# A change to a kernel

A Trainium2 kernel in raw Bass for eight cores. Each change is traced through the code before it is run; then its result is given, and at the end why.

## The inputs

From the reference program:

~~~python
kernel_name = 'mk_seq_preln_d1_jaxref_1024_6810e4'
def setup_inputs(seed: int = 0):
    np.random.seed(seed)
    _w = jnp.asarray
    def _L0_attn_setup():
        import jax, jax.numpy as jnp
        import numpy as np
        D_MODEL = 1024
        N_HEAD = 16
        HEAD_DIM = D_MODEL // N_HEAD
        LN_EPS = 1e-05
        def _split_heads(y, B, T):
            return y.reshape(B, T, N_HEAD, HEAD_DIM).transpose(1, 0, 2, 3)
        def _layernorm(y, gamma, beta):
            mu = jnp.mean(y, axis=-1, keepdims=True)
            var = jnp.mean(jnp.square(y - mu), axis=-1, keepdims=True)
            return (y - mu) * jax.lax.rsqrt(var + LN_EPS) * gamma + beta
        key = jax.random.key(seed)
        ks = jax.random.split(key, 8)
        B, T = (2, 2048)
        s = 1.0 / np.sqrt(D_MODEL)
        x = jax.random.normal(ks[0], (B, T, D_MODEL), dtype=jnp.float32)
        Wq = jax.random.uniform(ks[1], (D_MODEL, D_MODEL), jnp.float32, -s, s)
        Wk = jax.random.uniform(ks[2], (D_MODEL, D_MODEL), jnp.float32, -s, s)
        Wv = jax.random.uniform(ks[3], (D_MODEL, D_MODEL), jnp.float32, -s, s)
        Wg = jax.random.uniform(ks[4], (D_MODEL, D_MODEL), jnp.float32, -s, s)
        Wo = jax.random.uniform(ks[5], (D_MODEL, D_MODEL), jnp.float32, -s, s)
        gamma = jnp.ones((D_MODEL,), jnp.float32)
        beta = jnp.zeros((D_MODEL,), jnp.float32)
        return {'x': x, 'Wq': Wq, 'Wk': Wk, 'Wv': Wv, 'Wg': Wg, 'Wo': Wo, 'gamma': gamma, 'beta': beta}
    _L0_attn_in = _L0_attn_setup()
    def _L0_ffn_setup():
        import jax, jax.numpy as jnp
        import numpy as np
        DIM = 1024
        HIDDEN = 3072
        SCALE = 1.0 / 127.0
        def _dequant(w_int, dtype):
            return w_int.astype(dtype) * jnp.asarray(SCALE, dtype)
        key = jax.random.key(seed)
        k_x, k_g, k_u, k_d = jax.random.split(key, 4)
        x = jax.random.normal(k_x, (4, 2048, DIM), dtype=jnp.float32)
        w_gate = jax.random.randint(k_g, (HIDDEN, DIM), -127, 128, dtype=jnp.int32)
        w_up = jax.random.randint(k_u, (HIDDEN, DIM), -127, 128, dtype=jnp.int32)
        w_down = jax.random.randint(k_d, (DIM, HIDDEN), -127, 128, dtype=jnp.int32)
        return {'x': x, 'w_gate': w_gate, 'w_up': w_up, 'w_down': w_down}
    _L0_ffn_in = _L0_ffn_setup()
    _d = {
        "L0_attn_x": _L0_attn_in["x"],
        "L0_attn_Wq": _L0_attn_in["Wq"],
        "L0_attn_Wk": _L0_attn_in["Wk"],
        "L0_attn_Wv": _L0_attn_in["Wv"],
        "L0_attn_Wg": _L0_attn_in["Wg"],
        "L0_attn_Wo": _L0_attn_in["Wo"],
        "L0_attn_gamma": _L0_attn_in["gamma"],
        "L0_attn_beta": _L0_attn_in["beta"],
        "L0_ffn_w_gate": _L0_ffn_in["w_gate"],
        "L0_ffn_w_up": _L0_ffn_in["w_up"],
        "L0_ffn_w_down": _L0_ffn_in["w_down"],
    }
    _x0 = _d["L0_attn_x"]
    _d["L0_attn_x"] = jax.random.normal(jax.random.fold_in(jax.random.key(seed), 1), (1, 16384, 1024), dtype=_x0.dtype)
    del _x0
    return _d
~~~

## The kernel

This version passes the check below.

~~~python
import numpy as np
import concourse.bass as bass
import concourse.mybir as mybir
from concourse.bass_utils import run_bass_kernel_spmd
F32 = mybir.dt.float32
BF16 = mybir.dt.bfloat16
I32 = mybir.dt.int32
AF = mybir.ActivationFunctionType
ALU = mybir.AluOpType
NCORES = 8
D = 1024
C = 64
TILE = 128
T_OWN = 2048
WU = 256
T_ALL = T_OWN + WU
HID = 3072
NHC = HID // TILE
SCL = 1.0 / 127.0
EPS = 1e-5
NW = 18
NT = [2, 4, 4, 4, 4]
TB = [0, 2, 6, 10, 14]
NG = 5
V_RING = 7
NS = 6
NKT = 2
F_EARLY = 6
def group_of(w):
    return 0 if w < 2 else 1 + (w - 2) // 4
def place(w):
    return w if w < 2 else (w - 2) % 4
def projections(g):
    a, n = TB[g], NT[g]
    out = []
    for i in range(n):
        for hf in range(2):
            out += [("G", a + i, hf), ("V", a + i, hf)]
            if i:
                out.append(("L", a + i - 1, hf))
    out += [("L", a + n - 1, 0), ("L", a + n - 1, 1), ("ec", g)]
    out += [("K", g, p) for p in range(8)]
    if g:
        out += [("Q", g, p) for p in range(8)]
    return out
def hidden_order():
    early = [(hc, t4) for h3 in range(0, F_EARLY, 3) for t4 in range(2) for hc in range(h3, h3 + 3)]
    early += [(hc, 2) for hc in range(F_EARLY)]
    late = [(hc, 3) for hc in range(F_EARLY)]
    rest = [(hc, t4) for hc in range(F_EARLY, NHC) for t4 in range(4)]
    return early, late, rest
def order():
    out = []
    tiles = ("G", "V", "K", "Q", "F", "KT")
    def take(queue, n):
        got = []
        while queue and n:
            got.append(queue.pop(0))
            n -= got[-1][0] in tiles
        while queue and queue[0][0] not in tiles and not n:
            got.append(queue.pop(0))
        return got
    p0, p1 = projections(0), projections(1)
    k0 = [u for u in p0 if u[0] == "K"]
    out += [("ln1", 0), ("ln1", 1), ("warm", 30), ("n1", 0), ("T", 0, 0), ("T", 0, 1)]
    out += [("n1", 1), ("T", 1, 0), ("T", 1, 1), ("G4",), ("ln1", 2), ("ln1", 3)]
    late = []
    for w in range(NS):
        for hf in range(2):
            out.append(("G", w, hf))
            late.append(("L", w, hf))
            if len(late) > 2:
                out.append(late.pop(0))
                if out[-1] == ("L", 1, 1):
                    out.append(("ec", 0))
            if w >= 4:
                out += k0[:2]
                k0 = k0[2:]
        if w + 2 < NS:
            out.append(("n1", w + 2))
            if w + 4 < NS:
                out.append(("ln1", w + 4))
            out += [("T", w + 2, 0), ("T", w + 2, 1)]
    out += late + [("ec", 1)]
    out += [u for u in p1 if u[0] == "K"]
    out += [("KT", 0, 0), ("KT", 0, 1), ("KT", 1, 0), ("KT", 1, 1)]
    out += [u for u in p0 if u[0] == "V"]
    rest = [u for u in p1 if u[0] == "Q"]
    out += [("A", 0), ("kt", 2)] + take(rest, 1) + [("ln1", 6), ("n1", 6)] + take(rest, 1)
    out += [("A", 1), ("kt", 3)] + take(rest, 1) + [("ln1", 7), ("n1", 7)] + take(rest, 1)
    out += [("V", 2, 0), ("V", 2, 1), ("vs", 2), ("wo",), ("xr", 2), ("xr", 3)]
    rest += [u for u in p1 if u[0] == "V" and u[1] != 2]
    for j in range(8):
        out += take(rest, 1) + [("wm", j)] + take(rest, j % 4 == 3)
        if j in (2, 5):
            w = 8 + j // 3
            out += [("ln1", w), ("n1", w)]
    out += rest
    early, late, last = hidden_order()
    weights = {12: (0, 1), 13: (2,), 14: (3, 4), 15: (5,)}
    rows = {12: (0, 1, 2, 3), 13: (4, 5), 14: (6, 7), 15: (8, 9)}
    for g in range(1, NG):
        if g + 1 < NG:
            queue = projections(g + 1)
            counts = [(2, 2, 2, 1, 1)] * 4
        else:
            queue = [("F", hc, t4, k) for hc, t4 in early for k in "gu"]
            counts = [(3, 4, 0, 0, 0)] * 4
        for i in range(4):
            w = TB[g] + i
            n = counts[i]
            out.append(("A", w))
            out += [("wgu", hc) for hc in weights.get(w, ())]
            out += take(queue, n[0])
            out.append(("B", w))
            if w + 2 < NW and i != 2:
                out.append(("kt", w + 2))
            out += [("x2t", r) for r in rows.get(w, ())]
            out += take(queue, n[1])
            out.append(("ry", w))
            if w + 8 < NW:
                out.append(("ln1", w + 8))
            out += take(queue, n[2])
            if w + 8 < NW:
                out.append(("n1", w + 8))
            out.append(("C", w))
            out += take(queue, n[3])
            out.append(("ln2", w))
            out += take(queue, n[4])
            out.append(("n2", w))
            if w + 2 < NW and i == 2:
                out.append(("kt", w + 2))
            if w + 2 < NW:
                out.append(("xr", w + 2))
        out += queue
    out += [("F", hc, t4, k) for hc, t4 in late for k in "gu"]
    for i, (hc, t4) in enumerate(last):
        if t4 == 0:
            out.append(("wgu", hc))
        out += [("F", hc, t4, "g"), ("F", hc, t4, "u")]
        if t4 == 2 and hc % 2 == 0 and 3 <= hc // 2 < 11:
            out.append(("wd", hc // 2 - 3))
    out += [("rs", 0), ("rs", 1)]
    for ts in range(16):
        out += [("D", ts, 0), ("D", ts, 1)]
        if ts + 2 < 16:
            out.append(("rs", ts + 2))
    return out
class Own:
    def __init__(self, sem):
        self.n = {}
        self.last = (sem, 0)
    def saw(self, sem):
        self.n[sem.name] = self.n.get(sem.name, 0) + 1
        self.last = (sem, self.n[sem.name])
def build_program():
    nc = bass.Bass("TRN2", target_bir_lowering=False)
    xs = nc.dram_tensor("xs", [T_ALL, D], F32, kind="ExternalInput")
    wqT = nc.dram_tensor("wqT", [D, D], F32, kind="ExternalInput")
    wkT = nc.dram_tensor("wkT", [D, D], F32, kind="ExternalInput")
    wvT = nc.dram_tensor("wvT", [D, D], F32, kind="ExternalInput")
    wgT = nc.dram_tensor("wgT", [D, D], F32, kind="ExternalInput")
    woT = nc.dram_tensor("woT", [D, D], F32, kind="ExternalInput")
    gamT = nc.dram_tensor("gamT", [TILE, 8], F32, kind="ExternalInput")
    betT = nc.dram_tensor("betT", [TILE, 8], F32, kind="ExternalInput")
    wgi = nc.dram_tensor("wgi", [D, HID], I32, kind="ExternalInput")
    wui = nc.dram_tensor("wui", [D, HID], I32, kind="ExternalInput")
    wdi = nc.dram_tensor("wdi", [HID, D], I32, kind="ExternalInput")
    out = nc.dram_tensor("out", [T_OWN, D], F32, kind="ExternalOutput")
    x2d = nc.dram_tensor("x2d", [T_OWN, D], F32)
    a2d = nc.dram_tensor("a2d", [10 * TILE, D], BF16)
    tri = np.triu(np.ones((C, C), np.float32))
    maskt = nc.inline_tensor(np.tile(tri, (2, 8)), "mask_rep")
    tri2 = np.kron(np.eye(2, dtype=np.float32), tri)
    squares = [np.eye(TILE, dtype=np.float32), tri2, np.ones((TILE, TILE), np.float32)]
    sqt = nc.inline_tensor(np.concatenate(squares, 1), "squares")
    KB = 1024
    BASE = 16512
    def at(name, cols, dtype, kb):
        return nc.alloc_sbuf_tensor_at(name, [TILE, cols], dtype, offset=int(BASE + kb * KB))
    s_wg = at("s_wg", 8 * D, BF16, 0)
    s_wk = at("s_wk", 8 * D, BF16, 16)
    s_wq = at("s_wq", 8 * D, BF16, 32)
    s_wv = at("s_wv", 8 * D, BF16, 48)
    s_wo = at("s_wo", 8 * D, BF16, 64)
    s_xT = [at(f"s_xT{i}", 4096, BF16, 80 + 8 * i) for i in range(2)]
    s_q = [at(f"s_q{i}", 4096, BF16, 96 + 8 * i) for i in range(2)]
    s_k = [at(f"s_k{i}", 4096, BF16, 112 + 8 * i) for i in range(2)]
    s_V = [at(f"s_V{i}", D, BF16, 128 + 2 * i) for i in range(V_RING)]
    s_VS = [at(f"s_VS{i}", D, BF16, 142 + 2 * i) for i in range(2)]
    s_km = [at(f"s_km{i}", D, BF16, 146 + 2 * i) for i in range(2)]
    s_x = [at(f"s_x{i}", D, F32, 150 + 4 * i) for i in range(2)]
    s_xn = [at(f"s_xn{i}", D, BF16, 158 + 2 * i) for i in range(2)]
    s_e = [at(f"s_e{i}", 512, F32, 162 + 2 * i) for i in range(2)]
    s_S = [at(f"s_S{i}", 512, BF16, 166 + i) for i in range(4)]
    s_P = [at(f"s_P{i}", D, BF16, 170 + 2 * i) for i in range(2)]
    s_y = at("s_y", D, BF16, 174)
    s_yT = at("s_yT", D, BF16, 176)
    s_h = [at(f"s_h{i}", 512, BF16, 180 + i) for i in range(3)]
    s_ht = at("s_ht", 512, F32, 183)
    s_xr = [at(f"s_xr{i}", D, F32, 185 + 4 * i) for i in range(2)]
    s_a2 = [at(f"s_a2{i}", D, BF16, 193 + 2 * i) for i in range(2)]
    s_mask = at("s_mask", 512, BF16, 197)
    s_bw = at("s_bw", D, BF16, 198)
    s_ec = [at(f"s_ec{i}", 64, F32, 200 + 0.25 * i) for i in range(2)]
    s_c = at("s_c", 3 * TILE, BF16, 202.25)
    c_id, c_tri, c_ones = s_c[:, 0:TILE], s_c[:, TILE:2 * TILE], s_c[:, 2 * TILE:3 * TILE]
    c_one = s_c[:, 2 * TILE:2 * TILE + 1]
    s_eps = at("s_eps", 1, F32, 202)
    s_gam = at("s_gam", 8, F32, 201)
    s_bet = at("s_bet", 8, F32, 201.0625)
    s_st = [at(f"s_st{i}", 32, F32, 201.125 + 0.125 * i) for i in range(6)]
    s_gb = at("s_gb", D, BF16, 170)
    s_bb = at("s_bb", D, BF16, 172)
    s_xs = [s_x[0], s_x[1], s_xr[0], s_xr[1], at("s_xs4", D, F32, 170), at("s_xs5", D, F32, 174)]
    s_x2T = [at(f"s_x2T{i}", 4096, BF16, kb) for i, kb in enumerate((0, 8, 48, 56))]
    s_wgu = [at(f"s_wgu{i}", 2048, BF16, kb) for i, kb in enumerate((16, 20, 24, 28, 162, 158))]
    hff_kb = [32, 36, 40, 44, 88, 92]
    hff_kb += [kb for kb in range(64, 144, 4) if kb not in hff_kb]
    s_hff = [at(f"s_hff{i}", 2048, BF16, hff_kb[i]) for i in range(NHC)]
    s_wd = at("s_wd", NHC * D, BF16, 144)
    s_x2 = [at(f"s_x2{i}", D, F32, 192 + 4 * i) for i in range(2)]
    s_act = [at(f"s_act{i}", 512, F32, 203 + 2 * i) for i in range(2)]
    p_ring = [nc.alloc_psum_tensor(f"p_r{i}", [TILE, 512], F32) for i in range(4)]
    p_b = [nc.alloc_psum_tensor(f"p_b{i}", [TILE, 512], F32) for i in range(2)]
    p_s = [nc.alloc_psum_tensor(f"p_s{i}", [TILE, 512], F32) for i in range(2)]
    S = nc.alloc_semaphore
    w_in = {n: S(f"w_{n}") for n in ("wg0", "wg1", "wk", "wv", "wq", "wo", "sq", "c")}
    x_in = [S(f"x_in{i}") for i in range(NS)]
    xt_in = [S(f"xt_in{i}") for i in range(8)]
    yt_in = S("yt_in")
    kt_in = [S(f"kt_in{i}") for i in range(2)]
    xr_in = [S(f"xr_in{i}") for i in range(2)]
    x2_out = [S(f"x2_out{i}") for i in range(2)]
    a2_out = [S(f"a2_out{i}") for i in range(2)]
    x2t_in = [S(f"x2t_in{i}") for i in range(3)]
    x2s_in = [S(f"x2s_in{i}") for i in range(2)]
    wgu_in = [S(f"wgu_in{i}") for i in range(6)]
    wd_in = S("wd_in")
    rs_in = [S(f"rs_in{i}") for i in range(2)]
    o_out = [S(f"o_out{i}") for i in range(2)]
    pe_g, pe_l, pe_v, pe_k, pe_q = S("pe_g"), S("pe_l"), S("pe_v"), S("pe_k"), S("pe_q")
    pe_wo, pe_qk, pe_st, pe_y = S("pe_wo"), S("pe_qk"), S("pe_st"), S("pe_y")
    pe_t, pe_kt = S("pe_t"), S("pe_kt")
    pe_o, pe_f, pe_d = S("pe_o"), S("pe_f"), S("pe_d")
    a_e, a_S, a_E, a_v, a_y, a_si = S("a_e"), S("a_S"), S("a_E"), S("a_v"), S("a_y"), S("a_si")
    a_r1 = S("a_r1")
    a_xn, a_a2, a_m, a_ry = S("a_xn"), S("a_a2"), S("a_m"), S("a_ry")
    v_m, v_s1, v_k, v_q, v_ec = S("v_m"), S("v_s1"), S("v_k"), S("v_q"), S("v_ec")
    v_bw, v_wo, v_mask, v_add, v_h = S("v_bw"), S("v_wo"), S("v_mask"), S("v_add"), S("v_h")
    v_xn, v_t, v_km = S("v_xn"), S("v_t"), S("v_km")
    v_yv = S("v_yv")
    v_ys, v_o, v_s2, v_hff, v_res = S("v_ys"), S("v_o"), S("v_s2"), S("v_hff"), S("v_res")
    g_vs, g_xb, g_gb = S("g_vs"), S("g_xb"), S("g_gb")
    steps = order()
    RING = {"T": 1, "KT": 1, "G": 1, "L": 1, "V": 1, "K": 1, "Q": 1, "F": 1, "D": 1, "C": 2, "wo": 4}
    p_ring = p_ring + p_b + p_s
    bank = {}
    n_ring = 0
    n_banks = 8
    for st in steps:
        if st == ("A", 0):
            n_ring, n_banks = 0, 4
        for i in range(RING.get(st[0], 0)):
            if st[0] == "wo" and i >= 2:
                bank[(*st, i)] = 2 + i
            else:
                bank[(*st, i)] = n_ring % n_banks
                n_ring += 1
    f_at = {}
    for st in steps:
        if st[0] == "F" and st[3] == "g":
            f_at[st[1:3]] = len(f_at)
    n_of = {}
    for st in steps:
        if st[0] == "G":
            n_of[st[1:]] = len(n_of)
    sums = [st[1:] for st in steps if st[0] == "L"]
    assert sums == list(n_of)
    def decays(g):
        return 1 + max(n_of[(TB[g] + i, hf)] for i in range(NT[g]) for hf in range(2))
    def real(w):
        return w - 2
    def turned(w):
        g, wl = group_of(w), place(w)
        return xt_in[4 * (g % 2) + wl], 16 * (g // 2)
    def st_of(w):
        return s_st[w if w < NS else w % 2]
    def wgu_of(hc):
        return (4 + hc, 1) if hc < 2 else ((hc - 2) % 4, (hc - 2) // 4 + 1)
    def rows_of(w):
        if w < NS:
            return s_xs[w], x_in[w], 16
        return s_x[w % 2], x_in[w % 2], 16 * ((w - NS) // 2 + 2)
    def attention_over(e):
        e.wait_ge(pe_o, 32)
        e.wait_ge(a_a2, 16)
        e.wait_ge(x2_out[0], 16 * 8)
        e.wait_ge(x2_out[1], 16 * 8)
        e.wait_ge(x2s_in[0], 16 * 3)
        e.wait_ge(x2s_in[1], 16 * 3)
    def tensor_program(t):
        busy = [None] * 8
        def ring(key):
            b = bank[key]
            if busy[b] is not None:
                t.wait_ge(*busy[b])
            return b
        def gates(w, hf, b, j0, j1):
            g, wl = group_of(w), place(w)
            for j in range(j0, j1):
                mm = t.matmul(p_ring[b][:], s_xT[g % 2][:, 512 * j + TILE * wl:512 * j + TILE * (wl + 1)],
                              s_wg[:, D * j + 512 * hf:D * j + 512 * (hf + 1)],
                              start=(j == 0), stop=(j == 7))
            return mm
        for st in steps:
            kind = st[0]
            if kind == "warm":
                t.wait_ge(v_m, 1)
                for _ in range(st[1]):
                    t.matmul(p_ring[7][:], s_h[0][:, 0:TILE], s_h[0][:], start=True, stop=True)
            elif kind == "G4":
                t.wait_ge(w_in["wg0"], 16)
                t.wait_ge(v_t, 4)
                for w in range(2):
                    for hf in range(2):
                        gates(w, hf, ring(("G", w, hf, 0)), 0, 4)
            elif kind == "T":
                w, hf = st[1:]
                if w == 0 and hf == 0:
                    t.wait_ge(w_in["sq"], 16)
                t.wait_ge(v_xn, w + 1)
                b = ring((*st, 0))
                for q in range(4):
                    mm = t.matmul(p_ring[b][:, TILE * q:TILE * (q + 1)],
                                  s_xn[w % 2][:, 512 * hf + TILE * q:512 * hf + TILE * (q + 1)],
                                  c_id, start=True, stop=True)
                mm.then_inc(pe_t, 1)
                busy[b] = (v_t, 2 * w + hf + 1)
            elif kind == "KT":
                w, hf = st[1:]
                g, wl = group_of(w), place(w)
                t.wait_ge(v_k, 8 * (g + 1))
                b = ring((*st, 0))
                for q in range(4):
                    at_k = 1024 * wl + 512 * hf + TILE * q
                    mm = t.matmul(p_ring[b][:, TILE * q:TILE * (q + 1)], s_k[g % 2][:, at_k:at_k + TILE],
                                  c_id, start=True, stop=True)
                mm.then_inc(pe_kt, 1)
                busy[b] = (v_km, 2 * w + hf + 1)
            elif kind == "G":
                w, hf = st[1:]
                g, wl = group_of(w), place(w)
                if w < 2:
                    t.wait_ge(w_in["wg1"], 16)
                    b = bank[(*st, 0)]
                else:
                    if w < NS:
                        t.wait_ge(v_t, 2 * (w + 1))
                    else:
                        t.wait_ge(*turned(w))
                    b = ring((*st, 0))
                mm = gates(w, hf, b, 4 if w < 2 else 0, 8)
                mm.then_inc(pe_g, 1)
                busy[b] = (a_e, n_of[(w, hf)] + 1)
            elif kind == "L":
                w, hf = st[1:]
                n = n_of[(w, hf)]
                t.wait_ge(a_S, n + 1)
                b = ring((*st, 0))
                for q in range(4):
                    mm = t.matmul(p_ring[b][:, TILE * q:TILE * (q + 1)],
                                  s_S[n % 4][:, TILE * q:TILE * (q + 1)], c_tri, start=True, stop=True)
                mm.then_inc(pe_l, 1)
                busy[b] = (a_E, 2 * (n + 1))
            elif kind == "V":
                w, hf = st[1:]
                g, wl = group_of(w), place(w)
                if w == 0 and hf == 0:
                    t.wait_ge(w_in["wv"], 16)
                b = ring((*st, 0))
                for j in range(8):
                    mm = t.matmul(p_ring[b][:], s_xT[g % 2][:, 512 * j + TILE * wl:512 * j + TILE * (wl + 1)],
                                  s_wv[:, D * j + 512 * hf:D * j + 512 * (hf + 1)],
                                  start=(j == 0), stop=(j == 7))
                mm.then_inc(pe_v, 1)
                busy[b] = (a_v, 2 * w + hf + 1)
            elif kind in ("K", "Q"):
                g, p = st[1:]
                n = NT[g] * TILE
                s_w, name = (s_wk, "wk") if kind == "K" else (s_wq, "wq")
                if p == 0 and g == (0 if kind == "K" else 1):
                    t.wait_ge(w_in[name], 16)
                b = ring((*st, 0))
                for j in range(8):
                    mm = t.matmul(p_ring[b][:, 0:n], s_w[:, D * j + TILE * p:D * j + TILE * (p + 1)],
                                  s_xT[g % 2][:, 512 * j:512 * j + n],
                                  start=(j == 0), stop=(j == 7))
                if kind == "K":
                    mm.then_inc(pe_k, 1)
                    busy[b] = (v_k, 8 * g + p + 1)
                else:
                    mm.then_inc(pe_q, 1)
                    busy[b] = (v_q, 8 * (g - 1) + p + 1)
            elif kind == "wo":
                t.wait_ge(w_in["wo"], 16)
                t.wait_ge(g_gb, 2)
                for i in range(4):
                    hf = i % 2
                    lhs = s_bb if i < 2 else s_gb
                    b = ring((*st, i))
                    for j in range(8):
                        mm = t.matmul(p_ring[b][:], lhs[:, TILE * j:TILE * (j + 1)],
                                      s_wo[:, D * j + 512 * hf:D * j + 512 * (hf + 1)],
                                      start=(j == 0), stop=(j == 7))
                    mm.then_inc(pe_wo, 1)
                    busy[b] = (v_bw, i + 1) if i < 2 else (v_wo, 14 + i - 1)
            elif kind == "A":
                w = st[1]
                g, wl, r = group_of(w), place(w), w - 2
                if w >= 2:
                    t.wait_ge(v_k, 8 * (g + 1))
                    t.wait_ge(v_q, 8 * g)
                    for par in range(2):
                        if r:
                            t.wait_ge(a_y, 2 * (r - 1) + par + 1)
                            t.wait_ge(v_ys, 2 * (r - 1) + par + 1)
                        else:
                            t.wait_ge(*busy[4 + par])
                        for h in range(16):
                            hp, p = h % 2, h // 2
                            rows = slice(64 * hp, 64 * (hp + 1))
                            at_c = 512 * p + TILE * wl + C * par
                            at_k = 1024 * wl + TILE * p + C * par
                            mm = t.matmul(p_b[par][rows, C * p:C * (p + 1)],
                                          s_k[g % 2][rows, at_k:at_k + C],
                                          s_q[g % 2][rows, at_c:at_c + C], start=True, stop=True)
                        mm.then_inc(pe_qk, 1)
                if w < NKT:
                    t.wait_ge(v_km, 2 * (w + 1))
                else:
                    t.wait_ge(kt_in[w % 2], 16 * (w // 2 - NKT // 2 + 1))
                t.wait_ge(a_v, 2 * (w + 1))
                for par in range(2):
                    if w:
                        t.wait_ge(v_add, 2 * (w - 1) + par + 1)
                    elif busy[6 + par] is not None:
                        t.wait_ge(*busy[6 + par])
                    rows = slice(C * par, C * (par + 1))
                    for h in range(16):
                        hp, p = h % 2, h // 2
                        mm = t.matmul(p_s[par][64 * hp:64 * (hp + 1), C * p:C * (p + 1)],
                                      s_km[w % 2][rows, 64 * h:64 * (h + 1)],
                                      s_V[w % V_RING][rows, 64 * h:64 * (h + 1)], start=True, stop=True)
                    mm.then_inc(pe_st, 1)
            elif kind == "B":
                w = st[1]
                g, wl, r = group_of(w), place(w), w - 2
                t.wait_ge(g_vs, 2 * (r + 1))
                t.wait_ge(v_mask, 2 * (r + 1))
                t.wait_ge(v_h, 2 * w + 1)
                for p in range(8):
                    for hp, par in ((0, 0), (1, 1), (0, 1), (1, 0)):
                        h = 2 * p + hp
                        rows = slice(64 * hp, 64 * (hp + 1))
                        out_ap = p_b[hp][64 * par:64 * (par + 1), C * p:C * (p + 1)]
                        s_v = s_V[w % V_RING] if hp == par else s_VS[w % 2]
                        t.matmul(out_ap, s_P[w % 2][rows, 512 * par + C * p:512 * par + C * (p + 1)],
                                 s_v[rows, 64 * h:64 * (h + 1)], start=True, stop=False)
                        at_c = 512 * p + TILE * wl + C * par
                        mm = t.matmul(out_ap, s_q[g % 2][rows, at_c:at_c + C],
                                      s_h[(2 * w + par) % 3][rows, 64 * p:64 * (p + 1)],
                                      start=False, stop=True)
                mm.then_inc(pe_y, 1)
            elif kind == "C":
                w = st[1]
                r = w - 2
                t.wait_ge(yt_in, 16 * (r + 1))
                if r == 0:
                    t.wait_ge(v_wo, 16)
                for hf in range(2):
                    b = ring((*st, hf))
                    for j in range(8):
                        mm = t.matmul(p_ring[b][:], s_yT[:, TILE * j:TILE * (j + 1)],
                                      s_wo[:, D * j + 512 * hf:D * j + 512 * (hf + 1)],
                                      start=(j == 0), stop=(j == 7))
                    mm.then_inc(pe_o, 1)
                    busy[b] = (v_o, 2 * r + hf + 1)
            elif kind == "F":
                hc, t4, what = st[1:]
                i = f_at[(hc, t4)]
                if what == "g" and t4 in (0, 3):
                    slot, n = wgu_of(hc)
                    t.wait_ge(wgu_in[slot], 32 * n)
                if what == "g" and hc == 0:
                    if t4 < 3:
                        t.wait_ge(x2t_in[t4], 64 if t4 < 2 else 32)
                    if t4 >= 2:
                        t.wait_ge(x2s_in[0], 16 if t4 == 2 else 48)
                        t.wait_ge(x2s_in[1], 16 if t4 == 2 else 48)
                b = ring((*st, 0))
                at_w = 0 if what == "g" else D
                for j in range(8):
                    mm = t.matmul(p_ring[b][:], s_wgu[wgu_of(hc)[0]][:, at_w + TILE * j:at_w + TILE * (j + 1)],
                                  s_x2T[t4][:, 512 * j:512 * (j + 1)],
                                  start=(j == 0), stop=(j == 7))
                mm.then_inc(pe_f, 1)
                busy[b] = (a_si, i + 1) if what == "g" else (v_hff, i + 1)
            elif kind == "D":
                ts, hf = st[1:]
                if ts == 0 and hf == 0:
                    t.wait_ge(wd_in, 16 * 8)
                    t.wait_ge(v_hff, 4 * NHC)
                b = ring((*st, 0))
                for hc in range(NHC):
                    mm = t.matmul(p_ring[b][:], s_hff[hc][:, TILE * ts:TILE * (ts + 1)],
                                  s_wd[:, D * hc + 512 * hf:D * hc + 512 * (hf + 1)],
                                  start=(hc == 0), stop=(hc == NHC - 1))
                mm.then_inc(pe_d, 1)
                busy[b] = (v_res, 2 * ts + hf + 1)
    def vector_program(v):
        own = Own(v_m)
        def moments(src, st, sem):
            for hf in range(2):
                v.bn_stats(st[:, 6 * hf:6 * hf + 6], src[:, 512 * hf:512 * (hf + 1)]).then_inc(v_m, 1)
                own.saw(v_m)
            v.wait_ge(*own.last)
            v.bn_aggr(st[:, 12:14], st[:, 0:12]).then_inc(v_m, 1)
            own.saw(v_m)
            v.wait_ge(*own.last)
            v.tensor_scalar(st[:, 15:16], st[:, 12:13], -1.0, None, ALU.mult).then_inc(sem, 1)
            own.saw(sem)
        v.memset(s_h[0][:], 0.0).then_inc(v_m, 1)
        own.saw(v_m)
        v.memset(s_eps[:], EPS).then_inc(v_m, 1)
        own.saw(v_m)
        for st in steps:
            kind = st[0]
            if kind == "ln1":
                w = st[1]
                x, sem, n = rows_of(w)
                v.wait_ge(sem, n)
                if w >= NS:
                    v.wait_ge(*((v_xn, w - NS + 1) if w < NS + 2 else (a_xn, w - NS - 1)))
                moments(x, st_of(w), v_s1)
            elif kind == "n1" and st[1] < NS:
                w = st[1]
                sm = s_st[w]
                v.wait_ge(a_r1, w + 1)
                if w >= 2:
                    v.wait_ge(pe_t, 2 * (w - 1))
                v.tensor_scalar(s_xn[w % 2][:], s_xs[w][:], sm[:, 12:13], sm[:, 14:15],
                                ALU.subtract, ALU.mult).then_inc(v_xn, 1)
                own.saw(v_xn)
            elif kind == "T":
                w, hf = st[1:]
                g, wl = group_of(w), place(w)
                v.wait_ge(pe_t, 2 * w + hf + 1)
                v.tensor_copy(
                    s_xT[g % 2][:].rearrange("p (j q c) -> p j q c", j=8, q=4)[:, 4 * hf:4 * hf + 4, wl, :],
                    p_ring[bank[(*st, 0)]][:].rearrange("p (j c) -> p j c", j=4)).then_inc(v_t, 1)
                own.saw(v_t)
            elif kind == "KT":
                w, hf = st[1:]
                v.wait_ge(pe_kt, 2 * w + hf + 1)
                if w >= 2:
                    v.wait_ge(pe_st, 2 * (w - 1))
                v.tensor_copy(s_km[w % 2][:, 512 * hf:512 * (hf + 1)],
                              p_ring[bank[(*st, 0)]][:]).then_inc(v_km, 1)
                own.saw(v_km)
            elif kind == "ec":
                g = st[1]
                n = NT[g]
                v.wait_ge(a_E, 2 * decays(g))
                v.tensor_copy(
                    s_ec[g % 2][:, 0:16 * n].rearrange("p (c q) -> p c q", q=8),
                    s_q[g % 2][:].rearrange("p (q c o) -> p c q o", q=8, o=C)[:, 0:2 * n, :, C - 1]).then_inc(v_ec, 1)
                own.saw(v_ec)
            elif kind in ("K", "Q"):
                g, p = st[1:]
                n = NT[g] * TILE
                b = bank[(*st, 0)]
                if kind == "K":
                    buf = s_k[g % 2]
                    v.wait_ge(pe_k, 8 * g + p + 1)
                    if p == 0:
                        v.wait_ge(a_E, 2 * decays(g))
                    part = buf[:].rearrange("p (w q t) -> p w q t", q=8, t=TILE)[:, 0:NT[g], p, :]
                    v.tensor_tensor(part, p_ring[b][:, 0:n].rearrange("p (w t) -> p w t", t=TILE),
                                    part, ALU.mult).then_inc(v_k, 1)
                    own.saw(v_k)
                else:
                    buf = s_q[g % 2]
                    v.wait_ge(pe_q, 8 * (g - 1) + p + 1)
                    if p == 0:
                        v.wait_ge(v_ec, g + 1)
                    v.tensor_tensor(buf[:, 512 * p:512 * p + n], p_ring[b][:, 0:n],
                                    buf[:, 512 * p:512 * p + n], ALU.mult).then_inc(v_q, 1)
                    own.saw(v_q)
            elif kind == "wo":
                for hf in range(2):
                    v.wait_ge(pe_wo, hf + 1)
                    v.tensor_copy(s_bw[:, 512 * hf:512 * (hf + 1)],
                                  p_ring[bank[(*st, hf)]][:]).then_inc(v_bw, 1)
                    own.saw(v_bw)
            elif kind == "wm":
                j = st[1]
                for hf in range(2):
                    v.wait_ge(pe_wo, 3 + hf)
                    part = s_wo[:, D * j + 512 * hf:D * j + 512 * (hf + 1)]
                    v.scalar_tensor_tensor(part, part, s_gam[:, j:j + 1], p_ring[bank[("wo", 2 + hf)]][:],
                                           ALU.mult, ALU.subtract).then_inc(v_wo, 1)
                    own.saw(v_wo)
            elif kind == "A":
                w = st[1]
                g, wl, r = group_of(w), place(w), w - 2
                if w >= 2:
                    for par in range(2):
                        v.wait_ge(pe_qk, 2 * r + par + 1)
                        v.tensor_tensor(s_P[w % 2][:, 512 * par:512 * (par + 1)], p_b[par][:],
                                        s_mask[:], ALU.mult).then_inc(v_mask, 1)
                        own.saw(v_mask)
                for par in range(2):
                    ci = 2 * w + par
                    v.wait_ge(pe_st, ci + 1)
                    v.wait_ge(*((v_h, ci) if ci else own.last))
                    v.tensor_tensor(s_ht[:], p_s[par][:], s_h[ci % 3][:], ALU.add).then_inc(v_add, 1)
                    own.saw(v_add)
                    v.wait_ge(*own.last)
                    e0 = 8 * (2 * wl + par)
                    v.tensor_tensor(
                        s_h[(ci + 1) % 3][:].rearrange("p (q o) -> p q o", o=C),
                        s_ht[:].rearrange("p (q o) -> p q o", o=C),
                        s_ec[g % 2][:, e0:e0 + 8].unsqueeze(2).broadcast_to([TILE, 8, C]),
                        ALU.mult).then_inc(v_h, 1)
                    own.saw(v_h)
            elif kind == "B":
                w = st[1]
                r = w - 2
                sm = s_st[2 + w % 2]
                if r >= 2:
                    v.wait_ge(v_o, 2 * (r - 1))
                for hf in range(2):
                    v.wait_ge(a_y, 2 * r + hf + 1)
                    v.bn_stats(sm[:, 6 * hf:6 * hf + 6], p_b[hf][:]).then_inc(v_ys, 1)
                    own.saw(v_ys)
                v.wait_ge(*own.last)
                v.bn_aggr(sm[:, 12:14], sm[:, 0:12]).then_inc(v_yv, 1)
                own.saw(v_yv)
            elif kind == "C":
                w = st[1]
                r = w - 2
                sm = s_st[2 + w % 2]
                v.wait_ge(a_ry, r + 1)
                v.wait_ge(g_xb, r + 1)
                for hf in range(2):
                    v.wait_ge(pe_o, 2 * r + hf + 1)
                    half = s_xr[w % 2][:, 512 * hf:512 * (hf + 1)]
                    v.scalar_tensor_tensor(half, p_ring[bank[(*st, hf)]][:], sm[:, 14:15], half,
                                           ALU.mult, ALU.add).then_inc(v_o, 1)
                    own.saw(v_o)
            elif kind == "ln2":
                w = st[1]
                r = w - 2
                v.wait_ge(v_o, 2 * (r + 1))
                if r >= 2:
                    v.wait_ge(a_a2, r - 1)
                moments(s_xr[w % 2], s_st[4 + w % 2], v_s2)
            elif kind == "F" and st[3] == "u":
                hc, t4 = st[1:3]
                i = f_at[(hc, t4)]
                v.wait_ge(pe_f, 2 * (i + 1))
                v.wait_ge(a_si, i + 1)
                if hc == F_EARLY and t4 == 0:
                    attention_over(v)
                v.scalar_tensor_tensor(s_hff[hc][:, 512 * t4:512 * (t4 + 1)], p_ring[bank[(*st, 0)]][:],
                                       SCL * SCL, s_act[i % 2][:], ALU.mult, ALU.mult).then_inc(v_hff, 1)
                own.saw(v_hff)
            elif kind == "D":
                ts, hf = st[1:]
                v.wait_ge(pe_d, 2 * ts + hf + 1)
                v.wait_ge(rs_in[ts % 2], 16 * (ts // 2 + 1))
                half = s_x2[ts % 2][:, 512 * hf:512 * (hf + 1)]
                v.tensor_tensor(half, p_ring[bank[(*st, 0)]][:], half, ALU.add).then_inc(v_res, 1)
                own.saw(v_res)
    def scalar_program(s):
        own = Own(a_m)
        def roots(sm, sem):
            s.activation(sm[:, 16:17], sm[:, 13:14], AF.Ln, bias=s_eps[:]).then_inc(a_m, 1)
            own.saw(a_m)
            s.wait_ge(*own.last)
            s.activation(sm[:, 14:15], sm[:, 16:17], AF.Exp, scale=-0.5).then_inc(sem, 1)
            own.saw(sem)
        def normed(dst, src, sm, free, sem):
            roots(sm, a_m)
            s.wait_ge(*own.last)
            s.activation(sm[:, 17:18], sm[:, 15:16], AF.Copy, scale=sm[:, 14:15]).then_inc(a_m, 1)
            own.saw(a_m)
            s.wait_ge(*own.last)
            if free is not None:
                s.wait_ge(*free)
            s.activation(dst[:], src[:], AF.Identity, scale=sm[:, 14:15], bias=sm[:, 17:18]).then_inc(sem, 1)
            own.saw(sem)
        s.wait_ge(v_m, 2)
        s.activation(s_st[5][:, 16:17], s_eps[:], AF.Ln).then_inc(a_m, 1)
        own.saw(a_m)
        for st in steps:
            kind = st[0]
            if kind == "G":
                n = n_of[st[1:]]
                s.wait_ge(pe_g, n + 1)
                if n >= 2:
                    s.wait_ge(a_S, n - 1)
                s.activation(s_e[n % 2][:], p_ring[bank[(*st, 0)]][:], AF.Exp, scale=-1.0).then_inc(a_e, 1)
                s.wait_ge(a_e, n + 1)
                if n >= 4:
                    s.wait_ge(pe_l, n - 3)
                s.activation(s_S[n % 4][:], s_e[n % 2][:], AF.Ln, bias=1.0).then_inc(a_S, 1)
            elif kind == "ln1" and st[1] < NS:
                w = st[1]
                s.wait_ge(v_s1, w + 1)
                roots(s_st[w], a_r1)
            elif kind == "n1" and st[1] >= NS:
                w = st[1]
                s.wait_ge(v_s1, w + 1)
                free = (pe_t, 2 * (w - 1)) if w < NS + 2 else turned(w - 2)
                normed(s_xn[w % 2], s_x[w % 2], s_st[w % 2], free, a_xn)
            elif kind == "ry":
                r = st[1] - 2
                s.wait_ge(v_yv, r + 1)
                roots(s_st[2 + r % 2], a_ry)
            elif kind == "n2":
                w = st[1]
                r = w - 2
                s.wait_ge(v_s2, r + 1)
                if r < 2:
                    free = None
                elif r < 12:
                    free = (a2_out[w % 2], 16 * (r // 2))
                else:
                    free = (x2s_in[w % 2], 16 * (r // 2 - 5))
                normed(s_a2[w % 2], s_xr[w % 2], s_st[4 + w % 2], free, a_a2)
            elif kind == "L":
                w, hf = st[1:]
                g, wl = group_of(w), place(w)
                s.wait_ge(pe_l, n_of[(w, hf)] + 1)
                if g >= 2 and wl == 0 and hf == 0:
                    if g > 2:
                        s.wait_ge(pe_y, real(TB[g - 1]))
                    else:
                        s.wait_ge(pe_st, 4)
                cum = p_ring[bank[(*st, 0)]][:]
                s.activation(
                    s_q[g % 2][:].rearrange("p (q t) -> p q t", q=8)[:, 4 * hf:4 * hf + 4, TILE * wl:TILE * (wl + 1)],
                    cum.rearrange("p (q t) -> p q t", q=4), AF.Exp, scale=-1.0).then_inc(a_E, 1)
                at_w = 1024 * wl + 512 * hf
                s.activation(s_k[g % 2][:, at_w:at_w + 512], cum, AF.Exp, scale=1.0).then_inc(a_E, 1)
            elif kind == "V":
                w, hf = st[1:]
                s.wait_ge(pe_v, 2 * w + hf + 1)
                if w >= V_RING and hf == 0:
                    s.wait_ge(pe_st, 2 * (w - V_RING + 1))
                    if w - V_RING >= 2:
                        s.wait_ge(pe_y, real(w - V_RING) + 1)
                        s.wait_ge(g_vs, 2 * (real(w - V_RING) + 1))
                s.activation(s_V[w % V_RING][:, 512 * hf:512 * (hf + 1)], p_ring[bank[(*st, 0)]][:],
                             AF.Copy).then_inc(a_v, 1)
            elif kind == "B":
                w = st[1]
                r = w - 2
                if r:
                    s.wait_ge(yt_in, 16 * r)
                s.wait_ge(pe_y, r + 1)
                for hp in range(2):
                    s.activation(s_y[:].rearrange("p (q e o) -> p q e o", q=8, o=C)[:, :, hp, :],
                                 p_b[hp][:].rearrange("p (q o) -> p q o", o=C), AF.Copy).then_inc(a_y, 1)
            elif kind == "F" and st[3] == "g":
                hc, t4 = st[1:3]
                i = f_at[(hc, t4)]
                s.wait_ge(pe_f, 2 * i + 1)
                if i >= 2:
                    s.wait_ge(v_hff, i - 1)
                s.activation(s_act[i % 2][:], p_ring[bank[(*st, 0)]][:], AF.Silu, scale=SCL).then_inc(a_si, 1)
    def sync_program(sy):
        def load_x(w):
            x, sem, n = rows_of(w)
            if w >= NS:
                sy.wait_ge(*((v_xn, w - NS + 1) if w < NS + 2 else (a_xn, w - NS - 1)))
            sy.dma_start(out=x[:], in_=xs.ap()[TILE * w:TILE * (w + 1), :]).then_inc(sem, 16)
        def turn_k(w):
            g, wl = group_of(w), place(w)
            sy.wait_ge(v_k, 8 * (g + 1))
            if w >= 2:
                sy.wait_ge(pe_st, 2 * (w - 1))
            sy.dma_start(
                out=s_km[w % 2][:].rearrange("p (q c) -> p q c", c=TILE),
                in_=s_k[g % 2][:, 1024 * wl:1024 * (wl + 1)],
                transpose=True).then_inc(kt_in[w % 2], 16)
        load_x(0)
        load_x(1)
        for st in steps:
            kind = st[0]
            if kind == "n1" and NS - 2 <= st[1] < NS:
                load_x(st[1] + 2)
            elif kind == "n1" and st[1] >= NS:
                w = st[1]
                g, wl = group_of(w), place(w)
                sy.wait_ge(a_xn, w - NS + 1)
                if g >= 2:
                    sy.wait_ge(pe_v, 2 * TB[g - 1])
                    sy.wait_ge(pe_k, 8 * (g - 1))
                    sy.wait_ge(pe_q, 8 * (g - 2))
                sy.dma_start(
                    out=s_xT[g % 2][:].rearrange("p (j q c) -> p j q c", j=8, q=4)[:, :, wl, :],
                    in_=s_xn[w % 2][:].rearrange("p (j c) -> p j c", j=8),
                    transpose=True).then_inc(turned(w)[0], 16)
                if w + 2 < NW:
                    load_x(w + 2)
            elif kind == "kt":
                turn_k(st[1])
            elif kind == "B":
                r = st[1] - 2
                sy.wait_ge(a_y, 2 * (r + 1))
                if r:
                    sy.wait_ge(pe_o, 2 * r)
                sy.dma_start(out=s_yT[:].rearrange("p (q c) -> p q c", c=TILE), in_=s_y[:],
                             transpose=True).then_inc(yt_in, 16)
            elif kind == "xr":
                w = st[1]
                r = w - 2
                if r < 2:
                    sy.wait_ge(v_xn, w + 1)
                else:
                    sy.wait_ge(x2_out[w % 2], 16 * (r // 2))
                    sy.wait_ge(a_a2, r - 1)
                sy.dma_start(out=s_xr[w % 2][:], in_=xs.ap()[TILE * w:TILE * (w + 1), :]).then_inc(xr_in[w % 2], 16)
            elif kind == "ln2":
                w = st[1]
                r = w - 2
                sy.wait_ge(v_o, 2 * (r + 1))
                sy.dma_start(out=x2d.ap()[TILE * r:TILE * (r + 1), :], in_=s_xr[w % 2][:]).then_inc(x2_out[w % 2], 16)
            elif kind == "n2":
                w = st[1]
                r = w - 2
                sy.wait_ge(a_a2, r + 1)
                if r < 10:
                    sy.dma_start(out=a2d.ap()[TILE * r:TILE * (r + 1), :], in_=s_a2[w % 2][:]).then_inc(a2_out[w % 2], 16)
                else:
                    sy.wait_ge(pe_v, 2 * NW)
                    sy.dma_start(
                        out=s_x2T[r // 4][:].rearrange("p (j q c) -> p j q c", j=8, q=4)[:, :, r % 4, :],
                        in_=s_a2[w % 2][:].rearrange("p (j c) -> p j c", j=8),
                        transpose=True).then_inc(x2s_in[r % 2], 16)
            elif kind == "x2t":
                r = st[1]
                if r < 8:
                    sy.wait_ge(pe_g, 2 * NW)
                else:
                    sy.wait_ge(pe_v, 2 * NW)
                sy.wait_ge(a2_out[r % 2], 16 * (r // 2 + 1))
                sy.dma_start(
                    out=s_x2T[r // 4][:].rearrange("p (j q c) -> p j q c", j=8, q=4)[:, :, r % 4, :],
                    in_=a2d.ap()[TILE * r:TILE * (r + 1), :],
                    transpose=True).then_inc(x2t_in[r // 4], 16)
            elif kind == "rs":
                ts = st[1]
                if ts == 0:
                    attention_over(sy)
                if ts >= 2:
                    sy.wait_ge(o_out[ts % 2], 16 * (ts // 2))
                sy.dma_start(out=s_x2[ts % 2][:], in_=x2d.ap()[TILE * ts:TILE * (ts + 1), :]).then_inc(rs_in[ts % 2], 16)
            elif kind == "D" and st[1] == 15:
                ts, hf = st[1:]
                sy.wait_ge(v_res, 2 * ts + hf + 1)
                sy.dma_start(out=out.ap()[TILE * ts:TILE * (ts + 1), 512 * hf:512 * (hf + 1)],
                             in_=s_x2[ts % 2][:, 512 * hf:512 * (hf + 1)]).then_inc(o_out[ts % 2], 16)
            elif kind == "D" and st[2] == 1:
                ts = st[1]
                sy.wait_ge(v_res, 2 * (ts + 1))
                sy.dma_start(out=out.ap()[TILE * ts:TILE * (ts + 1), :], in_=s_x2[ts % 2][:]).then_inc(o_out[ts % 2], 16)
        sy.wait_ge(o_out[0], 16 * 8)
        sy.wait_ge(o_out[1], 16 * 9)
    def gpsimd_program(g_):
        def load_w(s_w, w, sem):
            g_.dma_start(out=s_w[:].rearrange("p (i e) -> p i e", i=8),
                         in_=w.ap().rearrange("(i p) e -> p i e", p=TILE)).then_inc(sem, 16)
        g_.dma_start(out=s_c[:], in_=sqt.ap()).then_inc(w_in["sq"], 16)
        for hf in range(2):
            g_.dma_start(
                out=s_wg[:].rearrange("p (i e) -> p i e", i=8)[:, 4 * hf:4 * hf + 4, :],
                in_=wgT.ap()[512 * hf:512 * (hf + 1), :].rearrange("(i p) e -> p i e", p=TILE)).then_inc(
                    w_in[f"wg{hf}"], 16)
        for w in range(2, NS):
            g_.dma_start(out=s_xs[w][:], in_=xs.ap()[TILE * w:TILE * (w + 1), :]).then_inc(x_in[w], 16)
        g_.dma_start(out=s_mask[:], in_=maskt.ap()).then_inc(w_in["c"], 16)
        g_.dma_start(out=s_gam[:], in_=gamT.ap()).then_inc(w_in["c"], 16)
        g_.dma_start(out=s_bet[:], in_=betT.ap()).then_inc(w_in["c"], 16)
        load_w(s_wk, wkT, w_in["wk"])
        load_w(s_wv, wvT, w_in["wv"])
        load_w(s_wq, wqT, w_in["wq"])
        load_w(s_wo, woT, w_in["wo"])
        own = Own(g_vs)
        def swap_v(w):
            r = w - 2
            g_.wait_ge(a_v, 2 * (w + 1))
            if r >= 2:
                g_.wait_ge(pe_y, r - 1)
            for par in range(2):
                if own.last[1]:
                    g_.wait_ge(*own.last)
                g_.tensor_copy(s_VS[w % 2][64 * par:64 * (par + 1), :],
                               s_V[w % V_RING][64 * (1 - par):64 * (2 - par), :]).then_inc(g_vs, 1)
                own.saw(g_vs)
        g_.wait_ge(w_in["c"], 16 * 3)
        g_.wait_ge(w_in["sq"], 16)
        g_.wait_ge(v_xn, NS - 1)
        for buf, col, sc in ((s_gb, s_gam, 1.0 / D), (s_bb, s_bet, 1.0)):
            for j in range(8):
                ins = g_.tensor_scalar(buf[:, TILE * j:TILE * (j + 1)], c_ones, col[:, j:j + 1], sc,
                                       ALU.mult, ALU.mult)
            ins.then_inc(g_gb, 1)
            own.saw(g_gb)
        for st in steps:
            kind = st[0]
            if kind == "vs":
                swap_v(st[1])
            elif kind == "A" and 2 <= st[1] < NW - 1:
                swap_v(st[1] + 1)
            elif kind == "xr":
                w = st[1]
                r = w - 2
                g_.wait_ge(xr_in[w % 2], 16 * (r // 2 + 1))
                if r == 0:
                    g_.wait_ge(v_bw, 2)
                if own.last[1]:
                    g_.wait_ge(*own.last)
                g_.tensor_tensor(s_xr[w % 2][:], s_xr[w % 2][:], s_bw[:], ALU.add).then_inc(g_xb, 1)
                own.saw(g_xb)
            elif kind == "wgu":
                hc = st[1]
                slot = wgu_of(hc)[0]
                if hc == 0:
                    g_.wait_ge(pe_g, 2 * NW)
                    g_.wait_ge(a_S, 2 * NW)
                elif hc == 2:
                    g_.wait_ge(pe_k, 8 * NG)
                elif hc >= F_EARLY:
                    g_.wait_ge(pe_f, 2 * (max(f_at[(hc - 4, t4)] for t4 in range(4)) + 1))
                for at_w, w in ((0, wgi), (D, wui)):
                    g_.dma_start(
                        out=s_wgu[slot][:, at_w:at_w + D].rearrange("p (i h) -> p i h", i=8),
                        in_=w.ap()[:, TILE * hc:TILE * (hc + 1)].rearrange(
                            "(i p) h -> p i h", p=TILE)).then_inc(wgu_in[slot], 16)
            elif kind == "wd":
                i = st[1]
                if i == 0:
                    attention_over(g_)
                g_.dma_start(
                    out=s_wd[:, 3 * D * i:3 * D * (i + 1)].rearrange("p (hc d) -> p hc d", hc=3),
                    in_=wdi.ap()[3 * TILE * i:3 * TILE * (i + 1), :].rearrange(
                        "(hc p) d -> p hc d", p=TILE)).then_inc(wd_in, 16)
    with nc.Block() as block:
        @block.tensor
        def _(t):
            tensor_program(t)
        @block.vector
        def _(v):
            vector_program(v)
        @block.scalar
        def _(s):
            scalar_program(s)
        @block.sync
        def _(sy):
            sync_program(sy)
        @block.gpsimd
        def _(g_):
            gpsimd_program(g_)
    return nc
def _shard_inputs(inputs):
    x = np.asarray(inputs["L0_attn_x"], np.float32).reshape(16384, D)
    wqT = np.ascontiguousarray(np.asarray(inputs["L0_attn_Wq"], np.float32).T)
    wkT = np.ascontiguousarray(np.asarray(inputs["L0_attn_Wk"], np.float32).T)
    wvT = np.ascontiguousarray(np.asarray(inputs["L0_attn_Wv"], np.float32).T)
    wgT = np.ascontiguousarray(np.asarray(inputs["L0_attn_Wg"], np.float32).T)
    woT = np.ascontiguousarray(np.asarray(inputs["L0_attn_Wo"], np.float32).T)
    gamT = np.ascontiguousarray(
        np.asarray(inputs["L0_attn_gamma"], np.float32).reshape(8, TILE).T)
    betT = np.ascontiguousarray(
        np.asarray(inputs["L0_attn_beta"], np.float32).reshape(8, TILE).T)
    wgi = np.ascontiguousarray(np.asarray(inputs["L0_ffn_w_gate"], np.int32).T)
    wui = np.ascontiguousarray(np.asarray(inputs["L0_ffn_w_up"], np.int32).T)
    wdi = np.ascontiguousarray(np.asarray(inputs["L0_ffn_w_down"], np.int32).T)
    in_maps = []
    for c in range(NCORES):
        lo = c * T_OWN
        if c == 0:
            xsl = np.concatenate([np.zeros((WU, D), np.float32), x[0:T_OWN]], 0)
        else:
            xsl = np.ascontiguousarray(x[lo - WU:lo + T_OWN])
        in_maps.append(dict(xs=xsl, wqT=wqT, wkT=wkT, wvT=wvT, wgT=wgT, woT=woT,
                            gamT=gamT, betT=betT, wgi=wgi, wui=wui, wdi=wdi))
    return in_maps
def kernel(**inputs):
    in_maps = _shard_inputs(inputs)
    nc = build_program()
    res = run_bass_kernel_spmd(nc, in_maps, core_ids=list(range(NCORES)))
    outs = [np.asarray(res.results[c]["out"]) for c in range(NCORES)]
    full = np.concatenate(outs, axis=0).reshape(1, 16384, D)
    return full.astype(np.float32)
~~~

## The check

Each version is built for the chip and then run in the instruction-level simulator with its race detector on. The run must end, and the outputs must be finite and agree with the reference within bounds. A version can fail by a data race, a semaphore race, a deadlock, NaN or inf, wrong values, a read of memory that it has not written, or a refusal by the build. The simulator fills memory that was never written with NaN and refuses most reads of bytes that still belong to an earlier tile.

## Change 1, to the kernel above

~~~diff
--- before.py
+++ after.py
@@ -35,14 +35,16 @@
     out = []
     for i in range(n):
         for hf in range(2):
-            out += [("G", a + i, hf), ("V", a + i, hf)]
+            out.append(("G", a + i, hf))
+            if i < n - 1:
+                out.append(("V", a + i, hf))
             if i:
                 out.append(("L", a + i - 1, hf))
     out += [("L", a + n - 1, 0), ("L", a + n - 1, 1), ("ec", g)]
     out += [("K", g, p) for p in range(8)]
     if g:
         out += [("Q", g, p) for p in range(8)]
-    return out
+    return out + [("V", a + n - 1, 0), ("V", a + n - 1, 1)]
 def hidden_order():
     early = [(hc, t4) for h3 in range(0, F_EARLY, 3) for t4 in range(2) for hc in range(h3, h3 + 3)]
     early += [(hc, 2) for hc in range(F_EARLY)]
@@ -102,7 +104,7 @@
     for g in range(1, NG):
         if g + 1 < NG:
             queue = projections(g + 1)
-            counts = [(2, 2, 2, 1, 1)] * 4
+            counts = [(3, 2, 2, 1, 0)] * 4
         else:
             queue = [("F", hc, t4, k) for hc, t4 in early for k in "gu"]
             counts = [(3, 4, 0, 0, 0)] * 4
~~~

### Trace

1. The hunks, in order.
 - Hunk 1a: in `projections`, `V` of a group's last tile is no longer emitted next to its `G`.
 - Hunk 1b: those two `V` units go to the end, behind `ec`, `K` and `Q`. This touches pe_v, a_v, the s_V slots, the reads of s_xT, and the bank rotation.
 - Hunk 2: `counts` goes from (2,2,2,1,1) to (3,2,2,1,0) for the loops g = 1, 2, 3, which draw from `projections(2)` to `projections(4)`.

2. Groups 0 and 1. `order` filters p0 and p1 by kind. The V units of p0 still read 0,0 0,1 1,0 1,1, and those of p1 apart from tile 2 still read 3, 4, 5. The preamble is unchanged, so only groups 2 to 4 move.

3. Does the queue still drain? One group has 8 G, 8 V, 8 K and 8 Q, which is 32 counted units. Each tile of the loop takes 3+2+2+1 = 8, and four tiles take 32. `L` and `ec` ride along uncounted. The queue empties at i = 3 on the fourth take, so `out += queue` adds nothing.

4. Do the counters keep their meaning? V units stay in ascending w, so `2 * w + hf + 1` matches pe_v and a_v. G and L keep their relative order, and `assert sums == list(n_of)` holds. Banks come from the same `steps` list, with `busy` following it, so the rotation remains guarded.

5. V slots. V(9) goes to slot 9 % 7 = 2, whose previous holder is tile 2. The scalar queue waits for pe_st 6, pe_y 1 and g_vs 2. V(13) reuses slot 6 from tile 6 and waits for pe_st 14 and pe_y 5; B(6) is issued at i = 0 of that loop, well before. V(17) reuses slot 3 from tile 10 and waits for A(10) and B(10), also earlier. These close.

6. Is s_xT overwritten before the late V reads it? The turn for group 4, in `n1` of tiles 14 to 17, waits for `pe_v` 2 * TB[3] = 20, so for V(9,1). That unit is issued at the end of loop g = 1, and the turns are issued in loop g = 2. For group 3 the value is 12, reached in the preamble. Both the protection and the progress hold.

7. Which other waits name pe_v? In the sync program, `n2` with r >= 10 has `sy.wait_ge(pe_v, 2 * NW)`, which is 36. The first such step is r = 10, w = 12. Tile 12 is i = 2 of loop g = 3 (tiles 10 to 13), and the queue there is `projections(4)`, which holds V(14) to V(17). Only V(17,1) brings pe_v to 36. Where does it now fall?

8. Units taken in loop g = 3: i = 0 takes 1-8, i = 1 takes 9-16, i = 2 takes 17-24, i = 3 takes 25-32. With V(17) last, V(17,0) is unit 31 and V(17,1) is unit 32. At i = 3 the emitted order is A(13), units 25-27, B(13), units 28-29, ry, units 30-31, C(13), unit 32. So V(17,1) is on the tensor queue behind C(13).

9. What does C(13) need? The tensor program has `t.wait_ge(yt_in, 16 * (r + 1))` with r = 11, so 192. The twelfth increment is the sync engine's transposing DMA at step B(13). The sync queue's order is n2(12), kt(14), xr(14), B(13). Its n2(12) first does `sy.wait_ge(a_a2, 11)`, which can be met, and then stands at pe_v 36.

10. Can anything else break this? The tensor queue issues in program order, as the Trainium skill's TensorE page says of matmuls, and its wait at C(13) stands before V(17,1). pe_v is incremented only by the `V` branch, and it stands at 35 after V(17,0). yt_in is incremented only by sync `B` steps, and it stands at 176 after B(12). Sync waits for tensor, tensor for sync, with no third producer. The cycle does not depend on timing.

11. Was the old order free of this? With V beside its G, V(17,1) came among the first 16 units, by the end of i = 1, before n2(12). The move created the cycle.

12. Does anything fail sooner? L(10) into s_q[1] waits for pe_y 4, through B(5). K and Q wait for a_E and v_ec, whose L and ec units precede them. No race or NaN appears before the stop.

13. Forecast: tensor stops at C(13) and sync at n2(12), each for ever. The circular wait is certain on every schedule and is the first fault met, so a deadlock is expected.

Verdict before the run: it deadlocks (chance of passing: 2 in 100).

### Result

The version deadlocked.

~~~text
DeadlockException: Deadlock detected!
simulate(): machine quiescent with 5 timeline(s) still parked — deadlock:
  Core 0: SP waits for PE, PE waits for SP.
  Core 0: SP is stuck at I-9787 (EventSemaphore, just before kernel.py:852): pe_v (Sem149) is 35 and must be >= 36. PE I-3848 (Matmult, kernel.py:385) would add 1, but comes 27 instructions after I-3821, where PE is stuck.
  Core 0: PE is stuck at I-3821 (EventSemaphore, just before kernel.py:486): yt_in (Sem122) is 176 and must be >= 192. SP I-9797 (DmaTransposeAnt, kernel.py:828) would add 16, but comes 10 instructions after I-9787, where SP is stuck; 4 more instructions would add to it.
  Core 0: ACT is stuck at I-9177 (EventSemaphore, just before kernel.py:768): pe_v (Sem149) is 35 and must be >= 36. PE I-3848 (Matmult, kernel.py:385) would add 1, but comes 27 instructions after I-3821, where PE is stuck.
  Core 0: PL is stuck at I-10091 (EventSemaphore, just before kernel.py:939): xr_in0 (Sem125) is 96 and must be >= 112. SP I-9794 (DMACopy, kernel.py:838) would add 16, but comes 7 instructions after I-9787, where SP is stuck; 1 more instruction would add to it.
  Core 0: DVE is stuck at I-7887 (EventSemaphore, just before kernel.py:661): pe_o (Sem158) is 22 and must be >= 23. PE I-3830 (Matmult, kernel.py:486) would add 1, but comes 9 instructions after I-3821, where PE is stuck; 9 more instructions would add to it.
~~~

## Trying a fix

Steps 8 to 10 found this: SP's pe_v 35 is the wait of n2(12), PE's yt_in 176 is the wait of C(13). The s_wv guard is needed, so V(17,1), unit 32, must be taken before C(13); shifting one count there keeps the V units last.

~~~diff
--- before.py
+++ after.py
@@ -105,5 +105,5 @@
         if g + 1 < NG:
             queue = projections(g + 1)
-            counts = [(3, 2, 2, 1, 0)] * 4
+            counts = [(3, 2, 2, 1, 0)] * 3 + [(3, 2, 3, 0, 0)]
         else:
             queue = [("F", hc, t4, k) for hc, t4 in early for k in "gu"]
~~~

Unit 32 now precedes C(13), so pe_v reaches 36 without yt_in 192. Its bank was last used by unit 28, Q(4,5), whose Vector read comes before step C(13). A(13) and B(13) need kt(13) and swap_v(13), both ahead of the stalled n2(12). Each tile still takes 8 units, 32 in all. The risk is a second fault in loop g = 4 that the stop hid; none is visible in the slot or s_xT guards. Chance of passing: 90 in 100.

The patched version passed the check.

The passing run confirms the cure: V(17,1) now precedes C(13) on the tensor queue, and the wait that guards `s_wv` stays whole. It was not run on a chip. The line also draws V(9,1) and V(13,1) before C(5) and C(9), which this fault did not need. Given up is the unit between C and ln2 in the last tile of three loops. "Must" is too strong: by the code, moving the sync queue's step n2(12) behind its step B(13) would also break this cycle, though no run shows it.

## Why change 1 failed

The rule comes from the code: each queue runs its waits in program order, so a producer may not stand behind a wait that only the waiting queue's own later step can release. Before the change, V beside G put V(17,1) among the first 16 units, ahead of n2(12). A chip would hang too; the Trainium skill's page on debugging hangs lists an unsatisfiable set of semaphore waits as a usual cause. No chip run is shown.

The trace in hindsight. The deadlock forecast was right. Steps 7 to 10 decided it, and they hold against the message. The recount also gives 11 for a_a2 at n2(12), and units 25 to 32 at i = 3. The patched version keeps both V units of the last tile at the end of groups 2, 3 and 4, and its passing run accepts that order, as steps 5 and 6 held for the slots and s_xT. In groups 0 and 1 the issue order does not change, as step 2 says. No step rested on left-out lines.

To carry over. When work is moved later in a shared issue order, find every wait in another queue that needs the moved work's increment, and check that the producer is not issued behind a wait that the waiting queue releases, directly or through other queues, only at a later step of its own.
